# A change to a kernel

A Trainium2 kernel in Tile. Each change is traced through the code before it is run; then its result is given, and at the end why.

## The inputs

From the reference program:

~~~python
kernel_name = 'mk_decoder_postln_d2_seqx_r4_b2a90a'
~~~

The reference program's inputs, by name, type and shape:

~~~text
x: float32 [4, 512, 256]
ctx_1024: float32 [4, 64, 256]
mask_Bx1xSxS2_bf0: bool [4, 1, 512, 64]
L0_attn_W_qkv: float32 [256, 768]
L0_attn_b_qkv: float32 [768]
L0_attn_W_out: float32 [256, 256]
L0_attn_b_out: float32 [256]
L0_xattn_Wq: float32 [256, 256]
L0_xattn_bq: float32 [256]
L0_xattn_Wk: float32 [256, 256]
L0_xattn_bk: float32 [256]
L0_xattn_Wv: float32 [256, 256]
L0_xattn_bv: float32 [256]
L0_xattn_Wo: float32 [256, 256]
L0_xattn_bo: float32 [256]
L0_ffn_routing_W: float32 [8, 256]
L0_ffn_expert_bias: float32 [8]
L0_ffn_sW1: float32 [256, 128]
L0_ffn_sb1: float32 [128]
L0_ffn_sW2: float32 [128, 256]
L0_ffn_sb2: float32 [256]
L0_ffn_rW1: float32 [8, 256, 128]
L0_ffn_rb1: float32 [8, 128]
L0_ffn_rW2: float32 [8, 128, 256]
L0_ffn_rb2: float32 [8, 256]
L1_attn_W: float32 [768, 256]
L1_attn_b: float32 [768]
L1_xattn_q_w: float32 [256, 256]
L1_xattn_q_b: float32 [256]
L1_xattn_k_w: float32 [256, 256]
L1_xattn_k_b: float32 [256]
L1_xattn_v_w: float32 [256, 256]
L1_xattn_v_b: float32 [256]
L1_xattn_o_w: float32 [256, 256]
L1_xattn_o_b: float32 [256]
L1_ffn_w_router: float32 [256, 8]
L1_ffn_w1: float32 [8, 256, 512]
L1_ffn_w3: float32 [8, 256, 512]
L1_ffn_w2: float32 [8, 512, 256]
L1_ffn_sw1: float32 [256, 512]
L1_ffn_sw3: float32 [256, 512]
L1_ffn_sw2: float32 [512, 256]
~~~

## The kernel

This version passes the check below. Parts that the changes do not touch are left out, as marked.

~~~python
from contextlib import ExitStack
from itertools import cycle
import concourse.bass as bass
import concourse.tile as tile
from concourse import mybir
from concourse._compat import with_exitstack
from concourse.masks import make_identity
F32 = mybir.dt.float32
F32R = mybir.dt.float32r
BF16 = mybir.dt.bfloat16
U8 = mybir.dt.uint8
I32 = mybir.dt.int32
AF = mybir.ActivationFunctionType
ALU = mybir.AluOpType
AX = mybir.AxisListType
P = 128
B, S, D, H, DH = 4, 512, 256, 16, 16
SC = 64
NT = S // P
E0, H0 = 8, 128
E1, H1 = 8, 512
WIN = 64
EPS = 1e-5
NEG = -1e30
X0 = 0.45
LAG, WLEN = 0.2, (1.0, 1.0, 1.0, 0.6)
TP, WT = 1.05, (2.3, 3.3, 4.3, 5.3)
EL, DOWN, MT, ML = 1.0, 4, 0.0, 1.0
SH = ((0, 4.3, 0.5), (1, 5.3, 0.6))
ALIAS = {"x": "t"}
JT = (2 * B * S + E1 * (P - 1)) // P
STOP = None
@with_exitstack
def decoder_kernel(ctx: ExitStack, tc: tile.TileContext, a: dict, out: bass.AP):
    nc = tc.nc
    def bc(ap, axis, n):
        ap = ap.unsqueeze(axis)
        shape = list(ap.shape)
        shape[axis] = n
        return ap.to_broadcast(shape)
    cpool = ctx.enter_context(tc.tile_pool(name="const", bufs=1))
    act = ctx.enter_context(tc.tile_pool(name="acts", bufs=1))
    small = ctx.enter_context(tc.tile_pool(name="small", bufs=3))
    dram = ctx.enter_context(tc.tile_pool(name="dram", bufs=1, space=bass.MemoryType.DRAM))
    ps = {}
    def psum(name, **n_banks):
        if ps:
            ps["stack"].close()
        ps.update(n=n_banks, stack=ExitStack())
        ps["pool"] = ps["stack"].enter_context(
            tc.tile_pool(name=name, bufs=1, space=bass.MemoryType.PSUM, reuse_waits="tile")
        )
    def bank(name, dt=F32, tag="t"):
        tag = ALIAS.get(tag, tag) if "o" in ps["n"] else tag
        return ps["pool"].tile([P, 512], dt, tag=tag, name=name, bufs=ps["n"][tag])
    def banks(name, dt=F32):
        return ps["pool"].tile([P, 2, 512], dt, tag="s", name=name, bufs=ps["n"]["s"])
    ctx.callback(lambda: ps["stack"].close())
    psum("ps1", s=2, t=3, o=1)
    def load(name, pool=None, tag=None):
        t = (pool or cpool).tile(list(a[name].shape), F32, tag=tag or name, name=name + "_sb")
        nc.sync.dma_start(out=t, in_=a[name])
        return t
    def load_rows(name, pool=None, tag=None):
        t = (pool or cpool).tile(
            [P, a[name].shape[-1]], F32, tag=tag or name, name=name + "_sb"
        )
        nc.sync.dma_start(out=t, in_=a[name].partition_broadcast(P))
        return t
    def fl(ap):
        n = len(ap.shape) - 1
        if n == 1:
            return ap
        names = " ".join(f"a{i}" for i in range(n))
        return ap.rearrange(f"p {names} -> p ({names})")
    def slot(pool, tag, n, name):
        return pool.tile([P, 2, n], F32R, tag=tag, name=name)
    def staging(pool, tag, bufs):
        return lambda name: pool.tile([P, 1024], F32, tag=tag, name=name, bufs=bufs)
    def quarters(t):
        parts = cycle(t[:, i * 1024 : (i + 1) * 1024] for i in range(4))
        return lambda name: next(parts)
    def load_split(name, room, stage, off=0, eng="act"):
        shape = list(a[name].shape)
        n = 1
        for k in shape[1:]:
            n *= k
        src = a[name]
        if len(shape) > 2:
            names = " ".join(f"a{i}" for i in range(len(shape) - 1))
            src = src.rearrange(f"p {names} -> p ({names})")
        for o in range(0, n, 1024):
            m = min(1024, n - o)
            f = stage(f"{name}_f{o}")[:, :m]
            nc.sync.dma_start(out=f, in_=src[:, o : o + m])
            hi, lo = (room[:, i, off + o : off + o + m] for i in range(2))
            if eng == "act":
                nc.scalar.copy(hi, f)
            else:
                nc.vector.tensor_copy(hi, f)
            (nc.gpsimd if eng == "pool" else nc.vector).tensor_tensor(
                out=lo, in0=f, in1=hi.bitcast(F32), op=ALU.subtract
            )
        parts = [room[:, i, off : off + n] for i in range(2)]
        if len(shape) == 3:
            return tuple(v.rearrange("p (a b) -> p a b", a=shape[1]) for v in parts)
        if len(shape) == 4:
            return tuple(
                v.rearrange("p (a b c) -> p a b c", a=shape[1], b=shape[2]) for v in parts
            )
        return tuple(parts)
    def split(pool, shape, src, tag, name, bufs=2):
        hi = pool.tile(shape, F32R, tag=tag + "h", name=name + "h", bufs=bufs)
        lo = pool.tile(shape, F32R, tag=tag + "l", name=name + "l", bufs=bufs)
        nc.scalar.copy(hi, src)
        nc.vector.tensor_tensor(out=lo, in0=src, in1=hi.bitcast(F32), op=ALU.subtract)
        return hi, lo
    def mm3(o, terms, start=True, stop=True):
        n = len(terms)
        for i, ((lh, ll), (rh, rl)) in enumerate(terms):
            nc.tensor.matmul(o, lhsT=lh, rhs=rh, start=start and i == 0, stop=False)
            nc.tensor.matmul(o, lhsT=lh, rhs=rl, start=False, stop=False)
            nc.tensor.matmul(o, lhsT=ll, rhs=rh, start=False, stop=stop and i == n - 1)
    def part(hl, f):
        return f(hl[0]), f(hl[1])
    xs = [act.tile([P, NT, D], F32, tag=f"x{b}", name=f"x{b}") for b in range(B)]
    ident = cpool.tile([P, P], F32, tag="ident", name="ident")
    make_identity(nc, ident)
    ident_r = cpool.tile([P, P], F32R, tag="identr", name="identr")
    nc.vector.tensor_copy(ident_r, ident)
    ident_b = cpool.tile([P, P], BF16, tag="identb", name="identb")
    nc.vector.tensor_copy(ident_b, ident)
    tmp = xs[3][:, 0, :P]
    nc.gpsimd.memset(tmp, 0.0)
    nc.gpsimd.affine_select(
# ... lines 136 to 138 left out
    causal = cpool.tile([P, P], BF16, tag="causal", name="causal")
    nc.vector.tensor_copy(causal, tmp)
    wtmp = xs[3][:, 1, :SC]
    nc.gpsimd.memset(wtmp, 0.0)
    nc.gpsimd.affine_select(
# ... lines 144 to 150 left out
    window = cpool.tile([P, 1, SC], BF16, tag="window", name="window")
    nc.vector.tensor_copy(window[:, 0], wtmp)
    zero_b = cpool.tile([P, P], BF16, tag="zerob", name="zerob")
    nc.vector.memset(zero_b, 0.0)
    own = cpool.tile([P, 8], F32, tag="own", name="own")
# ... lines 156 to 164 left out
    tri = cpool.tile([P, 8, 8], F32, tag="tri", name="tri")
# ... lines 166 to 170 left out
    powc = cpool.tile([P, 2, 32], F32, tag="powc", name="powc")
    nc.gpsimd.memset(powc[:, 0], -0.5)
    nc.gpsimd.memset(powc[:, 1], 0.5)
    def transposed(b, pool, bias=None, q0=0, nq=NT, bufs=1, tag="t", name="x"):
        n = nq * P
        hi = pool.tile([P, 2, n], F32R, tag=f"{name}Th", name=f"{name}T{b}{q0}h", bufs=bufs)
        lo = pool.tile([P, 2, n], F32R, tag=f"{name}Tl", name=f"{name}T{b}{q0}l", bufs=bufs)
        per = min(2, 4 // nq)
        for c0 in range(0, 2, per):
            tp = bank(f"tp{name}{b}{q0}{c0}", tag=tag)
            cs = slice(c0, c0 + per)
            for c in range(c0, c0 + per):
                for q in range(nq):
                    o = (c - c0) * n + q * P
                    nc.tensor.transpose(
                        tp[:, o : o + P], xs[b][:, q0 + q, c * P : (c + 1) * P], ident
                    )
            tv = tp[:, : per * n].rearrange("p (c t) -> p c t", c=per)
# ... lines 189 to 192 left out
        if bias is not None:
            x = xs[b][:, q0 : q0 + max(nq, 2)] if nq > 1 else xs[b]
            nc.gpsimd.tensor_tensor(out=x, in0=x, in1=bc(bias, 1, x.shape[1]), op=ALU.add)
        return hi, lo
    def layernorm(b, y, final=False, name="", qs=range(NT)):
        name = f"{name}{b}{qs[0]}"
        mv = small.tile([P, NT, 2], F32, tag="mv", name=f"mv{name}")
        for q in qs:
            st = small.tile([P, 6], F32, tag="st", name=f"st{name}{q}")
            nc.vector.bn_stats(out=st, in_=y[:, q])
            nc.vector.bn_aggr(out=mv[:, q, :], in_=st)
        rs = small.tile([P, NT], F32, tag="rs", name=f"rs{name}")
        s = slice(qs[0], qs[-1] + 1)
        nc.vector.tensor_scalar_add(rs[:, s], mv[:, s, 1], EPS)
        nc.gpsimd.tensor_tensor(out=rs[:, s], in0=rs[:, s], in1=powc[:, 0, s], op=ALU.pow)
        for q in qs:
            nc.vector.tensor_scalar(
                out=xs[b][:, q], in0=y[:, q], scalar1=mv[:, q, 0:1], scalar2=rs[:, q : q + 1],
                op0=ALU.subtract, op1=ALU.mult,
            )
            if final:
                t = b * NT + q
                nc.sync.dma_start(out=out[t * P : (t + 1) * P, :], in_=xs[b][:, q])
    def residual(b, y):
        x = fl(xs[b]).rearrange("p (n k) -> p n k", n=2)
        nc.vector.tensor_tensor(out=x, in0=y, in1=x, op=ALU.add)
    def quarter(y, q):
        return y[:, q // 2, (q % 2) * D : (q % 2 + 1) * D]
    def top2(lg, n, name):
        g = w["gk"].tile([P, n, 8, 8], F32, tag="tk_g", name=f"tg{name}", bufs=1)
        e = w["gk"].tile([P, n, 8, 8], F32, tag="tk_e", name=f"te{name}", bufs=1)
        other, mine = bc(lg, 2, 8), bc(lg, 3, 8)
        nc.vector.tensor_tensor(out=g, in0=other, in1=mine, op=ALU.is_gt)
        nc.vector.tensor_tensor(out=e, in0=other, in1=mine, op=ALU.is_equal)
        nc.vector.tensor_tensor(out=e, in0=e, in1=bc(tri, 1, n), op=ALU.mult)
        nc.vector.tensor_add(g, g, e)
        m = small.tile([P, n, 8], F32, tag="tk_m", name=f"tm{name}", bufs=1)
        nc.vector.tensor_reduce(out=m, in_=g, op=ALU.add, axis=AX.X)
        nc.vector.tensor_scalar(out=m, in0=m, scalar1=2.0, scalar2=None, op0=ALU.is_lt)
        return m
    def router(b, xT, wr, name):
        p = bank(f"lg{name}{b}", tag="h")
        mm3(
            p[:8],
            [(part(wr, lambda v: v[:, kc, :]), part(xT, lambda v: v[:, kc, :])) for kc in range(2)],
        )
        t = w["gk"].tile([P, S], F32, tag="lgT", name=f"lgT{name}{b}")
        nc.scalar.copy(t[:8], p[:8])
        p = bank(f"lt{name}{b}", tag="h")
        for q in range(NT):
            nc.tensor.transpose(p[:, q * 8 : (q + 1) * 8], t[:8, q * P : (q + 1) * P], ident[:8, :8])
        return p[:, : NT * 8].rearrange("p (q e) -> p q e", q=NT)
    def run(g):
        for _ in g:
            pass
    def emit(*items):
        events, seen = [], set()
        for k, (t0, t1, g, n, *_) in enumerate(items):
            for i in range(n):
                events.append((t0 + (t1 - t0) * i / n, k, i + 1 == n))
        for t, k, last in sorted(events):
            g = items[k][2]
            if len(items[k]) > 4 and k not in seen:
                close(items[k][4])
            seen.add(k)
            next(g, None)
            if last:
                run(g)
    def self_attention(pool, early, wts, prepare):
        wqkv, bqkv, wout, bout = wts
        st = []
        for n in range(2):
            t = early.tile([P, 8, 2, 64], F32R, tag=f"st{n}", name=f"st{n}", bufs=1)
            nc.gpsimd.memset(t.bitcast(F32), 0.0)
            if n:
                nc.gpsimd.memset(t[:, :, :, 32:34].bitcast(F32), 1.0)
            st.append(t)
        nms = []
        for i in range(2):
            nm = pool.tile([P, NT, 2, 64], F32R, tag=f"nm{i}", name=f"nm{i}", bufs=1)
            nc.gpsimd.memset(nm.bitcast(F32), 0.0)
            nms.append(nm)
        VW = DH + 1
        vas = []
        for i in range(2):
            va = pool.tile([P, 16, (NT - 1) * VW + 32], F32, tag=f"va{i}", name=f"va{i}", bufs=1)
            nc.gpsimd.memset(va, 0.0)
            for q in range(NT):
                nc.gpsimd.memset(va[:, :, q * VW + DH], 1.0)
            vas.append(va)
        scale = (2 * D) ** -0.5
        def project(b, pr, res):
            toks = slice(2 * pr * P, 2 * (pr + 1) * P)
            xf = early.tile([P, 2, 2 * P], F32, tag="xf", name=f"xf{b}{pr}")
            nc.sync.dma_start(out=xf, in_=a["xT"][:, b, :, toks])
            xT = split(early, [P, 2, 2 * P], xf, "x0", f"x0{b}{pr}", bufs=1)
            if pr == 0:
                nc.sync.dma_start(
                    out=xs[b], in_=a["x"][b * S : (b + 1) * S].rearrange("(q p) d -> p q d", p=P)
                )
            yield
            vst = early.tile([P, 2, D], F32, tag="vst", name=f"vst{b}{pr}", bufs=1)
            fs = []
            pb = bank(f"pv{b}{pr}")
            for i in range(2):
# ... lines 298 to 310 left out
                f = early.tile([P, 2, H, DH], F32, tag="qkf", name=f"qkf{b}{pr}{i}", bufs=2)
                nc.vector.tensor_tensor(out=fl(f), in0=pa, in1=bqkv[:, :512], op=ALU.add)
                fs.append(f)
                yield
            nc.vector.tensor_tensor(
# ... lines 316 to 318 left out
            vd = dram.tile([2 * P, D], F32, tag="vd", name=f"vd{b}{pr}", bufs=2)
# ... lines 320 to 328 left out
            ts = [
                pool.tile([P, P, H], F32R, tag=f"T{n}", name=f"T{n}{b}{pr}", bufs=4)
                for n in range(2)
            ]
            for hc in range(2):
                cs = slice(8 * hc, 8 * hc + 8)
                for n in range(2):
# ... lines 336 to 354 left out
                    yield
            res["qk"].append([fl(t) for t in ts])
            if pr == 0:
                nc.gpsimd.tensor_tensor(out=xs[b], in0=xs[b], in1=bc(bout, 1, NT), op=ALU.add)
        def maxima(b, res, hl, pr):
            qT, kT = res["qk"][pr]
            h0 = hl * S
            m = small.tile([P, NT, 2], F32, tag="m", name=f"m{b}{pr}{hl}", bufs=4)
# ... lines 363 to 398 left out
        def products(b, res, hl, on):
# ... lines 400 to 402 left out
            for kbs in ((0,), (1,), (2, 3)):
# ... lines 404 to 406 left out
                for pr in range(2):
# ... lines 408 to 417 left out
                    pt = pool.tile([P, 2, S], F32, tag="p", name=f"p{b}{hl}{kbs[0]}{pr}", bufs=3)
                    nc.scalar.activation(pt[:, :, :n], sp[:, :, :n], AF.Exp, scale=scale)
                    for kb, o in zip(kbs, offs):
# ... lines 421 to 424 left out
                        )
                    pts.append(pt)
                for kb, o in zip(kbs, offs):
                    for q in range(NT):
# ... lines 429 to 438 left out
        def output(b, on):
            onv = on.rearrange("p (t c) -> p t c", c=H)
            ot = pool.tile([P, NT, H, DH], F32, tag="ot", name=f"ot{b}")
            for cg in range(4):
# ... lines 443 to 446 left out
                rz = small.tile([P, 4, NT], F32, tag="rz", name=f"rz{b}{cg}")
# ... lines 448 to 453 left out
            for q in range(0, NT, 2):
# ... lines 455 to 466 left out
                for i in range(2):
# ... lines 468 to 474 left out
                    )
                x = fl(xs[b][:, q : q + 2])
                nc.vector.tensor_tensor(out=x, in0=yp, in1=x, op=ALU.add)
                layernorm(b, xs[b], name="sa", qs=range(q, q + 2))
                yield
        res = [dict(qk=[]) for _ in range(B)]
        on = [None] * B
        def attend(b, hl):
            if hl == 0:
                on[b] = pool.tile([P, 4 * S], F32, tag="on", name=f"on{b}")
            yield from products(b, res[b], hl, on[b])
        def later(f, *args):
            yield from f(*args)
# ... lines 488 to 492 left out
        for b in range(B):
            for hl in range(4):
                t = b + hl / 4
                items.append((t, t + 0.25, attend(b, hl), 3))
                if t:
                    for pr in range(2):
                        items.append(
                            (t - 0.25, t - 0.01, later(maxima, b, res[b], hl, pr), 3)
                        )
            if b:
                for pr in range(2):
                    items.append(
                        (b - 0.95 + 0.3 * pr, b - 0.6 + 0.3 * pr, project(b, pr, res[b]), 7)
                    )
                items.append((b, b + 0.25, later(lambda b: output(b, on[b]), b - 1), 6))
                if STOP != 0:
                    items.append((b + X0, b + X0 + 0.4, cross_attention(b - 1, 0), 18))
                    items.append((b + X0 + 0.4, b + X0 + 0.8, cross_attention(b - 1, 2), 18))
        emit(*items)
        return output(B - 1, on[B - 1])
    def context_keys(pool, b, c, k, name):
        kd = []
        for n in range(2):
            t = pool.tile([P, 8, SC], F32R, tag=f"kd{n}", name=f"kd{name}{n}{b}{c}")
            nc.gpsimd.tensor_tensor(
                out=t, in0=bc(k[n][:, c, b * SC : (b + 1) * SC].bitcast(F32), 1, 8),
                in1=bc(own, 2, SC), op=ALU.mult,
            )
            kd.append(fl(t))
        return kd
    def context_values(pool, ctxT, wv, bv, name):
        vds = []
        for b in range(B):
            vd = pool.tile([P, 8, 2, DH + 1], F32, tag=f"vd{b}", name=f"vd{name}{b}", bufs=1)
            nc.gpsimd.memset(vd, 0.0)
            vp = bank(f"cv{name}{b}", tag="x")
            for i in range(2):
# ... lines 530 to 544 left out
                )
            vds.append(vd)
        return vds
    def context_attention(pool, b, q0, nq, qT, vd, mask, wo, name):
# ... lines 549 to 552 left out
        sx = pool.tile([P, nq, 80], F32R, tag="sx", name=f"sx{b_}")
        nc.gpsimd.tensor_copy(sx[:, :, :SC], mask)
        oT = [
            pool.tile([P, 2, n], F32R, tag=f"xT{i}", name=f"oT{b_}{i}") for i in ("h", "l")
        ]
        for c in range(2):
            kd = context_keys(pool, b, c, w["k"], b_)
            nb = f"{b_}{c}"
            mx = small.tile([P, nq, 8], F32, tag=f"mx{nq}", name=f"mx{nb}", bufs=2)
# ... lines 562 to 581 left out
            mT = pool.tile([P, n], F32R, tag="mT", name=f"mT{nb}")
            nc.scalar.copy(mT[:80], tp[:80, :n])
            yield
            pT = pool.tile([P, 4, n], F32, tag="pT", name=f"pT{nb}")
# ... lines 586 to 602 left out
            of = pool.tile([P, nq, P], F32, tag="of", name=f"of{nb}")
# ... lines 604 to 612 left out
            z = small.tile([P, 8 * nq], F32, tag=f"z{nq}", name=f"z{nb}")
# ... lines 614 to 628 left out
        for q in range(nq):
# ... lines 630 to 636 left out
            )
        x = fl(xs[b][:, q0 : q0 + nq])
        nc.vector.tensor_tensor(out=x, in0=yp[:, : nq * D], in1=x, op=ALU.add)
        yield
    def cross_attention(b, q0, nq=2):
        pool = w["lw"]
        n = nq * P
        m8 = pool.tile([P, nq, SC], U8, tag="m8", name=f"m8{b}{q0}")
# ... lines 645 to 647 left out
        mask = pool.tile([P, nq, SC], BF16, tag="mask", name=f"mask{b}{q0}")
# ... lines 649 to 651 left out
        qT = [pool.tile([P, 2, n], F32R, tag=f"q{i}", name=f"q{i}{b}{q0}") for i in ("h", "l")]
# ... lines 653 to 670 left out
        yield from context_attention(pool, b, q0, nq, qT, w["vd"][b], mask, w["wo0"], "a")
        layernorm(b, xs[b], name="xa", qs=range(q0, q0 + nq))
        yield
    def moe0(pool, b, w):
# ... lines 675 to 677 left out
        lg = small.tile([P, NT, E0], F32, tag="lg", name=f"lg0{b}")
        nc.vector.tensor_tensor(out=lg, in0=lp, in1=bc(w["br0"], 1, NT), op=ALU.add)
        m = top2(lg, NT, f"a{b}")
        new = lambda n: small.tile([P, NT, E0], F32, tag="sp_" + n, name=f"sp{n}{b}", bufs=1)
# ... lines 682 to 702 left out
        cf = small.tile([P, NT, E0], F32, tag="cf", name=f"cf{b}", bufs=2)
# ... lines 704 to 708 left out
        cs = w["gk"].tile([P, NT, 64], F32R, tag="cs", name=f"cs{b}", bufs=1)
# ... lines 710 to 718 left out
        cT = w["gk"].tile([P, S], F32R, tag="cT", name=f"cT{b}", bufs=1)[:64]
# ... lines 720 to 732 left out
        def down(hT, e_):
            for q in range(NT):
                tok = slice(q * P, (q + 1) * P)
                mm3(
                    quarter(yp, q),
                    [(part(hT, lambda v: v[:, tok]), part(w["w2a"], lambda v: v[:, e_, :]))],
                    start=False, stop=e_ == E0 and q % 2 == 1,
                )
        prev = None
        for e_ in range(E0 + 1):
# ... lines 743 to 750 left out
            hf = pool.tile([P, S], F32, tag="hf", name=f"hf{b}{e_}", bufs=2)
# ... lines 752 to 756 left out
            hi = pool.tile([P, S], F32R, tag="hTh", name=f"hTh{b}{e_}", bufs=2)
            lo = pool.tile([P, S], F32R, tag="hTl", name=f"hTl{b}{e_}", bufs=2)
# ... lines 759 to 767 left out
        residual(b, yp)
        layernorm(b, xs[b], name="m0")
        yield
    def query_softmax_attention(pool, b, w):
# ... lines 772 to 774 left out
        for n in range(2):
            hi = pool.tile([P, 2, S], F32R, tag=f"qk{n}h", name=f"qk{n}h{b}", bufs=1)
            lo = pool.tile([P, 2, S], F32R, tag=f"qk{n}l", name=f"qk{n}l{b}", bufs=1)
            for c in range(2):
# ... lines 779 to 794 left out
                yield
            qk.append((hi, lo))
        qT, kT = qk
        vh = pool.tile([P, NT, D], F32R, tag="v1h", name=f"v1h{b}", bufs=1)
        vl = pool.tile([P, NT, D], F32R, tag="v1l", name=f"v1l{b}", bufs=1)
        pr = pool.tile([P, 2, NT, S], F32R, tag="pr", name=f"pr{b}", bufs=1)
        ph, pl = pr[:, 0], pr[:, 1]
        for j in range(NT):
# ... lines 803 to 811 left out
            v = pool.tile([P, D], F32, tag="v1", name=f"v1{b}{j}", bufs=1)
# ... lines 813 to 821 left out
            mx = small.tile([P, 1], F32, tag="m1", name=f"m1{b}{j}")
            nc.vector.tensor_reduce(out=mx, in_=sp, op=ALU.max, axis=AX.X, negate=True)
            nc.vector.tensor_scalar_mul(mx, mx, 1.0 / D)
            z = small.tile([P, 1], F32, tag="z1", name=f"z1{b}{j}")
            pf = pool.tile([P, S], F32, tag="pf", name=f"pf{b}{j}", bufs=2)
# ... lines 827 to 836 left out
        for q in range(NT):
# ... lines 838 to 845 left out
            )
            nc.vector.tensor_tensor(out=xs[b][:, q], in0=yp[:, :D], in1=xs[b][:, q], op=ALU.add)
            yield
        layernorm(b, xs[b], name="l1")
        yield
    def rotated(pool, p, bias, rope, which, name):
        t = pool.tile([P, 2, H, 2, 8], F32, tag="of", name=f"wx{name}")
        x, u = t[:, 0], t[:, 1]
        nc.vector.tensor_tensor(out=fl(x), in0=p, in1=bias, op=ALU.add)
        w = pool.tile([P, H, 2, 8], F32, tag="mT", name=f"ww{name}")
# ... lines 856 to 872 left out
    def window_attention(b):
# ... lines 874 to 885 left out
        qT = [pool.tile([P, 2, P], F32R, tag=f"q{i}", name=f"wq{i}{b}") for i in ("h", "l")]
# ... lines 887 to 889 left out
        yield from context_attention(pool, b, 0, 1, qT, w["vd"][b], window, w["co"], "b")
        layernorm(b, xs[b], name="wa")
        yield
    def gates(b, xT, w, m_all, cw_all):
        lg = small.tile([P, NT, E1], F32, tag="lg", name=f"lg1{b}")
# ... lines 895 to 898 left out
        mx = small.tile([P, NT], F32, tag="rmx", name=f"rmx{b}")
# ... lines 900 to 907 left out
    def shared_expert(pool, b, xT, w):
# ... lines 909 to 911 left out
        def down(hT, fc):
            for q in range(NT):
                tok = slice(q * P, (q + 1) * P)
                mm3(
                    quarter(yp, q),
                    [(part(hT, lambda v: v[:, tok]), part(w["s2"], lambda v: v[:, fc, :]))],
                    start=False, stop=fc == 3 and q % 2 == 1,
                )
        prev = None
        for fc in range(4):
# ... lines 922 to 931 left out
            sg = pool.tile([P, S], F32, tag="hf", name=f"sg{b}{fc}", bufs=2)
            nc.scalar.activation(sg, h1, AF.Silu)
            nc.vector.tensor_tensor(out=sg, in0=h3, in1=sg, op=ALU.mult)
            hi = pool.tile([P, S], F32R, tag="hTh", name=f"gTh{b}{fc}", bufs=2)
            lo = pool.tile([P, S], F32R, tag="hTl", name=f"gTl{b}{fc}", bufs=2)
# ... lines 937 to 945 left out
        residual(b, yp)
        nc.sync.dma_start(out=rows(acc, b), in_=xs[b])
        yield
    def dispatch(pool, gk, wp, c, m, cw):
        n = B * NT
        keep = ("gs", "src", "dst", "eid")
        new = lambda shape, name, dt=F32: (wp if name in keep else pool).tile(
            [P] + shape, dt, tag="d_" + name, name="d_" + name
# ... lines 954 to 960 left out
        nc.tensor.matmul(pt[:, : n * E1], lhsT=c["before"], rhs=fl(mb), start=True, stop=True)
# ... lines 962 to 971 left out
            out=g, in0=bc(inc[:, n - 1], 2, 16), in1=bc(c["k16"], 1, E1), op=ALU.is_gt
        )
        ct, st, en = new([E1], "ct"), new([E1], "st"), new([E1], "en")
        nc.vector.tensor_reduce(out=ct, in_=g, op=ALU.add, axis=AX.X)
        g8 = new([E1, E1], "g8")
        nc.vector.tensor_tensor(out=g8, in0=bc(ct, 1, E1), in1=tri, op=ALU.mult)
        nc.vector.tensor_reduce(out=st, in_=g8, op=ALU.add, axis=AX.X)
        nc.vector.tensor_tensor(out=en, in0=st, in1=ct, op=ALU.add)
        ge = new([JT, E1], "ge")
        nc.vector.tensor_tensor(
            out=ge, in0=bc(c["j"], 2, E1), in1=bc(en, 1, JT), op=ALU.is_ge
        )
        ef, eid = new([JT], "ef"), new([JT], "eid", I32)
        nc.vector.tensor_reduce(out=ef, in_=ge, op=ALU.add, axis=AX.X)
        nc.vector.tensor_scalar_min(eid, ef, float(E1 - 1))
        pos = new([n, E1], "pos")
        nc.vector.tensor_tensor(out=pos, in0=inc, in1=pre, op=ALU.add)
        nc.vector.tensor_tensor(out=pos, in0=pos, in1=inc0(c, tot, new), op=ALU.subtract)
        nc.vector.tensor_scalar_mul(st, st, float(P))
        nc.vector.tensor_tensor(out=pos, in0=pos, in1=bc(st, 1, n), op=ALU.add)
        ta, tb = new([n, E1], "ta"), new([n, E1], "tb")
        nc.vector.tensor_scalar(
            out=ta, in0=m, scalar1=-8192.0, scalar2=8192.0, op0=ALU.mult, op1=ALU.add
        )
        nc.vector.tensor_tensor(out=ta, in0=ta, in1=pos, op=ALU.add)
        nc.vector.tensor_tensor(out=tb, in0=pos, in1=m, op=ALU.mult)
        ps_ab = new([2, n], "pab")
        nc.vector.tensor_reduce(out=ps_ab[:, 0], in_=ta, op=ALU.min, axis=AX.X)
        nc.vector.tensor_reduce(out=ps_ab[:, 1], in_=tb, op=ALU.max, axis=AX.X)
        vals = new([2, 2, n], "vals")
        for i, t in enumerate((ta, tb)):
            nc.vector.tensor_tensor(out=t, in0=t, in1=bc(ps_ab[:, i], 2, E1), op=ALU.is_equal)
            nc.gpsimd.tensor_tensor(out=t, in0=t, in1=cw, op=ALU.mult)
            nc.vector.tensor_reduce(out=vals[:, 1, i], in_=t, op=ALU.add, axis=AX.X)
            nc.gpsimd.tensor_scalar(
                out=vals[:, 0, i], in0=c["t16"], scalar1=float(P), scalar2=c["lane1"],
                op0=ALU.mult, op1=ALU.add,
            )
        pi, li, ti = new([2, n], "pi", I32), new([2, n], "li", I32), new([2, n], "ti", I32)
        nc.vector.tensor_copy(pi, ps_ab)
        nc.vector.tensor_scalar(out=li, in0=pi, scalar1=P - 1, scalar2=None, op0=ALU.bitwise_and)
        nc.vector.tensor_scalar(
            out=ti, in0=pi, scalar1=7, scalar2=None, op0=ALU.logical_shift_right
        )
        lf, tf = new([2, n], "lf"), new([2, n], "tf")
        nc.vector.tensor_copy(lf, li)
        nc.vector.tensor_copy(tf, ti)
        tab = bank("d_tab")
        for i in range(2):
            for t0 in range(0, n, 8):
                ts = slice(t0, t0 + 8)
                ln = gk.tile([P, 8, P], F32, tag=("gTh", "gTl")[t0 // 8], name=f"d_ln{i}{t0}", bufs=1)
                oh = pool.tile([P, 8, JT], F32, tag="d_oh", name=f"d_oh{i}{t0}", bufs=1)
                rv = pool.tile([P, 8, 2, JT], F32, tag="d_rv", name=f"d_rv{i}{t0}", bufs=2)
                nc.vector.tensor_tensor(
                    out=oh, in0=bc(c["j"], 1, 8), in1=bc(tf[:, i, ts], 2, JT), op=ALU.is_equal
                )
                for v in range(2):
                    nc.gpsimd.tensor_tensor(
                        out=rv[:, :, v], in0=oh, in1=bc(vals[:, v, i, ts], 2, JT), op=ALU.mult
                    )
                nc.vector.tensor_tensor(
                    out=ln, in0=bc(c["l128"], 1, 8), in1=bc(lf[:, i, ts], 2, P), op=ALU.is_equal
                )
                for u in range(8):
                    nc.tensor.matmul(
                        tab[:, : 2 * JT], lhsT=ln[:, u], rhs=fl(rv[:, u]),
                        start=i + t0 + u == 0, stop=(i, t0, u) == (1, n - 8, 7),
                    )
        tv = new([2, JT], "tv")
        nc.vector.tensor_copy(fl(tv), tab[:, : 2 * JT])
        pd = new([JT], "pd")
        dr, gs = tv[:, 0], new([JT], "gs")
        nc.vector.tensor_copy(gs, tv[:, 1])
        src, dst = new([JT], "src", I32), new([JT], "dst", I32)
        nc.vector.tensor_scalar(
            out=src, in0=dr, scalar1=-1.0, scalar2=0.0, op0=ALU.add, op1=ALU.max
        )
        nc.vector.tensor_scalar(
            out=pd, in0=dr, scalar1=0.0, scalar2=c["spare"], op0=ALU.is_equal, op1=ALU.mult
        )
        nc.vector.scalar_tensor_tensor(
            out=dst, in0=dr, scalar=-1.0, in1=pd, op0=ALU.add, op1=ALU.add
        )
        return src, dst, gs, eid
    def inc0(c, tot, new):
        t = new([B * NT, E1], "tot")
        nc.vector.tensor_copy(t, tot)
        return t
    def expert_tile(pool, j, xd, acc, src, dst, gs, eid, w):
        e = nc.values_load(
            eid[0:1, j : j + 1], engines=[mybir.EngineType.PE], min_val=0, max_val=E1 - 1,
            skip_runtime_bounds_check_because="it is a sum of ones, at most 7 by the minimum",
        )
        own_w = lambda t: t[:, bass.ds(e, 1)]
        xg = pool.tile([P, D], F32, tag="xg", name=f"xg{j}", bufs=3)
        nc.gpsimd.indirect_dma_start(
            out=xg, out_offset=None, in_=xd,
            in_offset=bass.IndirectOffsetOnAxis(ap=src[:, j : j + 1], axis=0),
        )
        tp = bank(f"xt{j}")
        for k in range(2):
            nc.tensor.transpose(tp[:, k * P : (k + 1) * P], xg[:, k * P : (k + 1) * P], ident)
        xt = split(pool, [P, 2, P], tp[:, : 2 * P].rearrange("p (k t) -> p k t", k=2), "xt", f"xt{j}")
        hp = [bank(f"hp{j}{n}", tag="h") for n in range(2)]
        for n in range(2):
            mm3(
                hp[n],
                [
                    (part(xt, lambda v: v[:, k]), part(w[("e1", "e3")[n]][k], lambda v: fl(own_w(v))))
                    for k in range(2)
                ],
            )
        sg = pool.tile([P, H1], F32, tag="esg", name=f"esg{j}", bufs=2)
        nc.scalar.activation(sg, hp[0], AF.Silu)
        nc.vector.tensor_tensor(out=sg, in0=hp[1], in1=sg, op=ALU.mult)
        yield
        ht = bank(f"ht{j}")
        for k in range(4):
            nc.tensor.transpose(ht[:, k * P : (k + 1) * P], sg[:, k * P : (k + 1) * P], ident)
        hT = pool.tile([P, 4, P], F32, tag="ehT", name=f"ehT{j}", bufs=DOWN)
        nc.scalar.copy(fl(hT), ht)
        yield
        yp = bank(f"ey{j}")
        for k in range(4):
            nc.tensor.matmul(
                yp[:, :D], lhsT=hT[:, k], rhs=fl(own_w(w["e2"][k // 2])[:, :, k % 2]),
                start=k == 0, stop=k == 3,
            )
        y = pool.tile([P, D], F32, tag="ye", name=f"ye{j}", bufs=2)
        nc.scalar.activation(y, yp[:, :D], AF.Copy, scale=gs[:, j : j + 1])
        nc.gpsimd.indirect_dma_start(
            out=acc, out_offset=bass.IndirectOffsetOnAxis(ap=dst[:, j : j + 1], axis=0),
            in_=y, in_offset=None, compute_op=ALU.add,
        )
        yield
    def dump():
        for b in range(B):
            nc.sync.dma_start(
                out=out[b * S : (b + 1) * S].rearrange("(q p) d -> p q d", p=P), in_=xs[b]
            )
    w = {}
    stacks = {}
    def open_pool(name, side):
        stacks[name] = ExitStack()
        return stacks[name].enter_context(
            tc.tile_pool(name=name, bufs=1, side=side, reuse_waits="tile")
        )
    def close(*names):
        for name in names:
            stacks.pop(name).close()
    def selectors(pool, stage):
        w["sel"] = pool.tile([P, 4 * P], F32R, tag="sel", name="sel")
        f = stage("sel_f")[:, : 4 * P]
        nc.sync.dma_start(out=f, in_=a["sel"])
        nc.scalar.copy(w["sel"], f)
    def expert_weights(n):
        e8 = lambda pool, tag, n, dt: pool.tile([P, E1, n], dt, tag=tag, name=tag)
        pool = open_pool(f"e{n}", "left")
        if n == 2:
            w["e2"] = [pool.tile([P, E1, 2, D], F32, tag=f"e2{k}", name=f"e2{k}") for k in range(2)]
            for k in range(2):
                for e in range(0, E1, 2):
                    nc.sync.dma_start(out=w["e2"][k][:, e : e + 2], in_=a["g2"][k, :, e : e + 2])
            return
        los = [e8(pool, f"e{n}l{k}", H1, F32R) for k in range(2)]
        for k in range(2):
            for e in range(0, E1, 2):
                nc.sync.dma_start(
                    out=los[k][:, e : e + 2].bitcast(F32), in_=a[f"g{n}"][k, :, e : e + 2]
                )
        yield
        pool = open_pool(f"e{n}h", "left")
        his = [e8(pool, f"e{n}h{k}", H1, F32R) for k in range(2)]
        w[f"e{n}"] = list(zip(his, los))
        for k, (hi, lo) in enumerate(w[f"e{n}"]):
            for e in range(E1):
                nc.scalar.copy(hi[:, e], lo[:, e].bitcast(F32))
                (nc.gpsimd if e % 2 else nc.vector).tensor_tensor(
                    out=lo[:, e], in0=lo[:, e].bitcast(F32), in1=hi[:, e].bitcast(F32), op=ALU.subtract
                )
                if e % 2:
                    yield
    def context_setup(wp, which):
        t = wp.tile([P, 2, 2, D], F32, tag="pT", name=f"ctx{which}")
        ctxT, wk = t[:, 0], t[:, 1]
        wv = wp.tile([P, 2, D], F32, tag="xTh", name=f"cwv{which}")
        rows = wp.tile([P, 2, D], F32, tag="qh", name=f"cb{which}")
        for v, n in ((ctxT, "ctxT"), (wk, ("wk0", "ck")[which]), (wv, ("wv0", "cv")[which])):
            nc.sync.dma_start(out=v, in_=a[n])
        bv, bk = rows[:, 0], rows[:, 1]
        nc.sync.dma_start(out=bv, in_=a[("bv0", "bcv")[which]].partition_broadcast(P))
        kh = wp.tile([P, 2, B * SC], F32R, tag="kh", name=f"kh{which}")
        kl = wp.tile([P, 2, B * SC], F32R, tag="kl", name=f"kl{which}")
# ... lines 1166 to 1197 left out
    def output_biases(pool, stage, f):
        b2 = pool.tile([P, D], F32R, tag="b2", name="b2")
        one = load("first", stage)
        nc.sync.dma_start(out=f[:64, :D], in_=a["b2"])
        h = stage.tile([P, D], F32R, tag="v1", name="b2_h")
# ... lines 1203 to 1213 left out
        return b2
    lw = w["lw"] = open_pool("lw", "left")
    early = open_pool("p1b", "right")
    pool = open_pool("p1a", "right")
    wqkv = load_split("wqkv", slot(early, "wqkv", 1536, "wqkv"), staging(pool, "p", 3))
    bqkv = load_rows("bqkv", early)
    wout = load_split("wout", slot(pool, "wout", 512, "wout"), staging(pool, "p", 3))
    bout = load_rows("bout", early)
    def prepare():
        context_setup(lw, 0)
        for n in ("wq0", "wo0"):
            w[n] = load_split(n, slot(lw, n[:2], 512, n), staging(lw, "pT", 1))
        w["bq0"], w["bo0"] = load("bq0", lw), load_rows("bo0", lw, tag="bo")
        selectors(lw, staging(lw, "pT", 1))
        yield
# ... lines 1229 to 1235 left out
    if STOP == 1:
# ... lines 1237 to 1239 left out
        return dump()
    keep = open_pool("keep", "right")
    mw = open_pool("mw", "right")
    wk = open_pool("wk", "right")
    gk = w["gk"] = open_pool("gk", "right")
    stage = quarters(open_pool("stage", "right").tile([P, 4096], F32, tag="f", name="stage1"))
    w["w1a"] = load_split("w1a", slot(mw, "w1", 2304, "w1a"), stage)
# ... lines 1247 to 1249 left out
    w["b1a"], w["b2"] = load("b1a", gk), output_biases(gk, gk, stage("b2_f"))
    w["sel2"] = gk.tile([P, 9], F32R, tag="sel2", name="sel2")
    f = stage("sel2_f")[:, :9]
    nc.sync.dma_start(out=f, in_=a["sel2"])
    nc.scalar.copy(w["sel2"], f)
    close("stage")
    emit(
        (0.0, 0.5, cross_attention(B - 1, 0), 18), (0.5, 1.0, cross_attention(B - 1, 2), 18),
        (0.0, 1.0, moe0(wk, 0, w), 22),
    )
    close("lw")
    qp = open_pool("qp", "left")
    stage = quarters(qp.tile([P, 4096], F32, tag="pr", name="stage2"))
    w["wqk1"] = load_split("wqk1", slot(qp, "wqk1", 1024, "wqk1"), stage)
    w["wv1"] = load_split("wv1", slot(qp, "wv1", 512, "wv1"), stage)
    w["bqk1"], w["bv1"] = load("bqk1", qp), load_rows("bv1", qp)
    items = [(b, b + 1, moe0(wk, b, w), 22) for b in range(1, B)]
    if STOP == 2:
        emit(*items)
        close("gk", "wk", "mw", "keep", "qp")
        return dump()
    items += [
        (b + 1 + LAG, b + 2 + LAG, query_softmax_attention(qp, b, w), 14) for b in range(B - 1)
    ]
    last = query_softmax_attention(qp, B - 1, w)
    if STOP == 3:
        emit(*items)
        run(last)
        close("gk", "wk", "mw", "keep", "qp")
        return dump()
    ww = w["ww"] = open_pool("ww", "right")
    c = {n: load(n, gk) for n in ("k16", "j", "t16", "lane1", "spare", "l128")}
    m_all = gk.tile([P, B * NT, E1], F32, tag="m_all", name="m_all")
    cw_all = gk.tile([P, B * NT, E1], F32, tag="cw_all", name="cw_all")
    xd = dram.tile([B * S, D], F32, tag="xd", name="xd")
    acc = dram.tile([B * S + P, D], F32, tag="acc", name="acc")
    rows = lambda t, b: t[b * S : (b + 1) * S].rearrange("(q p) d -> p q d", p=P)
    zero = wk.tile([P, S], F32, tag="hf", name="zero", bufs=2)[:, :D]
    nc.gpsimd.memset(zero, 0.0)
    nc.sync.dma_start(out=acc[B * S :], in_=zero)
    def prepare_windows():
        w["bco"], w["bcq"] = load_rows("bco", ww), load_rows("bcq", ww)
        w["rope"] = load("rope", ww)
        stage = staging(ww, "pT", 1)
        selectors(ww, stage)
        context_setup(ww, 1)
        w["cq"] = load_split("cq", slot(ww, "wq", 512, "cq"), stage)
        w["co"] = load_split("co", slot(ww, "wo", 512, "co"), stage)
        w["wr1"] = load_split("wr1", slot(ww, "wr1", 16, "wr1"), stage)
        yield
    def prepare_shared():
        stage = staging(ww, "pT", 1)
        r1, r2 = slot(mw, "w1", 2304, "s13"), slot(mw, "w2", 2304, "s2")
        for n, r, o in (("s1", r1, 0), ("s3", r1, 1024), ("s2", r2, 0)):
            w[n] = load_split(n, r, stage, off=o, eng="pool")
            yield
    def after_attention(b):
        yield from window_attention(b)
        if STOP is None:
            nc.sync.dma_start(out=rows(xd, b), in_=xs[b])
            xT = transposed(b, gk, bufs=1, tag="h", name="g")
            yield
            gates(b, xT, w, m_all, cw_all)
            yield
    def shared(b):
        yield from shared_expert(wk, b, transposed(b, wk, bufs=1, tag="h", name="e"), w)
    items.append((TP, TP + 0.1, prepare_windows(), 1))
    items.append((4.01, 4.02, prepare_shared(), 3))
    items += [(WT[b], WT[b] + WLEN[b], after_attention(b), 17) for b in range(B)]
    items += [(t, t + ln, shared(b), 9) for b, t, ln in SH]
    items.append((B + LAG, B + 1 + LAG, last, 14))
    items.append((B + 1 + LAG, B + 1 + LAG + EL, expert_weights(1), 9, "qp"))
    emit(*items)
    if STOP == 4:
        close("ww", "gk", "wk", "mw", "keep", "e1h", "e1")
        return dump()
    close("ww")
    psum("ps4", s=1, t=4, h=2)
    hk = open_pool("hk", "right")
    bf = hk.tile([P, P], F32, tag="before", name="before_f")
    nc.sync.dma_start(out=bf, in_=a["before"])
    c["before"] = hk.tile([P, P], BF16, tag="beforeb", name="before_b")
    nc.vector.tensor_copy(c["before"], bf)
    c["ones"] = hk.tile([P, P], BF16, tag="onesb", name="ones_b")
    nc.vector.memset(c["ones"], 1.0)
    more = expert_weights(3)
    next(more)
    src, dst, gs, eid = dispatch(hk, gk, keep, c, m_all, cw_all)
    close("hk", "gk")
    emit((MT, MT + ML, more, 8), (0, 1, shared(2), 9), (1, 2, shared(3), 9))
    close("wk", "mw")
    psum("ps5", t=4, h=4)
    run(expert_weights(2))
    tk = open_pool("tk", "right")
    stages = [expert_tile(tk, j, xd, acc, src, dst, gs, eid, w) for j in range(JT)]
    for j in range(JT + DOWN):
        for d in (0, 1, DOWN):
            if 0 <= j - d < JT:
                next(stages[j - d])
    for b in range(B):
        nc.sync.dma_start(out=xs[b], in_=rows(acc, b))
        layernorm(b, xs[b], final=True, name="fin")
    close("tk", "keep", "e2", "e3h", "e3", "e1h", "e1")
def _layouts(i):
    import numpy as np
    i = {k: np.asarray(v) for k, v in i.items()}
    f = np.float32
    def rows(w):
        return w.reshape(2, P, -1).transpose(1, 0, 2)
    o = {}
    x = i["x"].reshape(B * S, D)
    o["x"] = x
    o["xT"] = x.reshape(B, S, 2, P).transpose(3, 0, 2, 1)
    n = "L0_attn_"
    o["wqkv"] = i[n + "W_qkv"].reshape(2, P, H, 3, DH).transpose(1, 0, 3, 2, 4).reshape(P, 2, 3 * D)
    o["bqkv"] = i[n + "b_qkv"].reshape(H, 3, DH).transpose(1, 0, 2).reshape(1, 3 * D)
    o["wout"] = rows(i[n + "W_out"])
    o["bout"] = i[n + "b_out"][None]
    o["ctxT"] = i["ctx_1024"].reshape(B * SC, 2, P).transpose(2, 1, 0)
    o["mask"] = i["mask_Bx1xSxS2_bf0"].reshape(B, S, SC)
    n = "L0_xattn_"
    for c in "qkvo":
        o[f"w{c}0"] = rows(i[f"{n}W{c}"].T)
    for c in "qk":
        o[f"b{c}0"] = i[f"{n}b{c}"].reshape(2, P).T
    for c in "vo":
        o[f"b{c}0"] = i[f"{n}b{c}"][None]
    n = "L0_ffn_"
    o["wr0"] = rows(i[n + "routing_W"].T)
    o["br0"] = i[n + "expert_bias"][None]
    w1 = np.concatenate([i[n + "rW1"], i[n + "sW1"][None]])
    o["w1a"] = w1.reshape(E0 + 1, 2, P, H0).transpose(2, 1, 0, 3)
    o["b1a"] = np.concatenate([i[n + "rb1"], i[n + "sb1"][None]]).T
    o["w2a"] = np.concatenate([i[n + "rW2"], i[n + "sW2"][None]]).transpose(1, 0, 2)
    b2 = np.concatenate([i[n + "rb2"]] * 3 + [i[n + "sb2"][None]] * 2)
    o["b2"] = np.concatenate([b2, np.zeros((64 - len(b2), D), f)])
    first = np.ones((64, 1), f)
    first[16:24] = first[25:26] = 0
    o["first"] = first
    sel, sel2 = np.zeros((P, 4, P), f), np.zeros((P, 9), f)
    for h in range(8):
        cols = slice(h % 2 * SC, (h % 2 + 1) * SC)
        sel[:SC, h // 2, cols] = np.eye(SC)
        sel[[SC + h, SC + 8 + h], h // 2, cols] = 1
    for e in range(E0):
        sel2[[e, E0 + e], e] = 1
    sel2[24:26, E0] = 1
    o["sel"], o["sel2"] = sel.reshape(P, -1), sel2
    w, bias = i["L1_attn_W"].T, i["L1_attn_b"]
    o["wqk1"] = rows(w[:, : 2 * D])
    o["bqk1"] = bias[: 2 * D].reshape(4, P).T
    o["wv1"] = rows(w[:, 2 * D :])
    o["bv1"] = bias[None, 2 * D :]
    n = "L1_xattn_"
    for c in "qkvo":
        o["c" + c] = rows(i[f"{n}{c}_w"].T)
        o["bc" + c] = i[f"{n}{c}_b"][None]
    half = DH // 2
    freqs = (f(1.0) / f(10000.0) ** (np.arange(half, dtype=f) / f(half))).astype(f)
    ang = np.arange(P, dtype=f)[:, None] * freqs[None, :]
    cs = np.stack([np.cos(ang), np.sin(ang)], 1).astype(f)
    o["rope"] = np.stack([cs, np.concatenate([cs[:SC], cs[:SC]])], 1)
    n = "L1_ffn_"
    o["wr1"] = rows(i[n + "w_router"])
    for c in "13":
        o["g" + c] = i[f"{n}w{c}"].reshape(E1, 2, P, H1).transpose(1, 2, 0, 3)
        o["s" + c] = rows(i[f"{n}sw{c}"])
    o["g2"] = i[n + "w2"].reshape(E1, 2, 2, P, D).transpose(1, 3, 0, 2, 4)
    o["s2"] = i[n + "sw2"].reshape(4, P, D).transpose(1, 0, 2)
    lane = np.arange(P, dtype=f)
    row = lambda v: np.broadcast_to(np.asarray(v, f), (P, len(v)))
    o["k16"] = row(np.arange(16) * P)
    o["t16"] = row(np.arange(B * NT))
    o["j"] = row(np.arange(JT))
    o["l128"] = row(lane)
    o["lane1"] = lane[:, None] + 1
    o["spare"] = lane[:, None] + (B * S + 1)
    o["before"] = (lane[:, None] < lane[None, :]).astype(f)
    return {k: np.ascontiguousarray(v) for k, v in o.items()}
def kernel(**inputs):
    import concourse.bacc as bacc
    import numpy as np
    from concourse.bass_utils import run_bass_kernel_spmd
    nc = bacc.Bacc("TRN2", target_bir_lowering=False, num_devices=1)
    arrays, aps = {}, {}
    for name, v in _layouts(inputs).items():
        arrays[f"in_{name}"] = v
        aps[name] = nc.dram_tensor(
            f"in_{name}", v.shape, mybir.dt.from_np(v.dtype), kind="ExternalInput"
        ).ap()
    out = nc.dram_tensor("out_0", (B * S, D), F32, kind="ExternalOutput").ap()
# ... lines 1441 to 1445 left out
~~~

## The check

Each version is built for the chip and then run in the instruction-level simulator with its race detector on. The run must end, and the outputs must be finite and agree with the reference within bounds. A version can fail by a data race, a semaphore race, a deadlock, NaN or inf, wrong values, a read of memory that it has not written, or a refusal by the build. The simulator fills memory that was never written with NaN and refuses most reads of bytes that still belong to an earlier tile. Tile gives a tile its slot at its first write; tiles of one tag take their slots in the order in which the code first writes them, while other ready work may be reordered; a deadlock over slots is found when the kernel is built. The race detector takes semaphore waits and drains, with what follows from them, as order. Queue order serves between TensorE's matmuls and transposes, except in the row-tile case below; on another engine it does not order a compute instruction's write after an earlier compute instruction's read, whatever the distance. It also counts as data races, when nothing orders them, two engines on one PSUM bank and 32-partition quadrant, reads included; two matmuls from different row tiles of one tiling mode into one bank and quadrant; and two Pool instructions in which different Q7 cores both read or both write the same 16 partitions, the cores being counted from each operand's start partition. A wait on an engine's compute instruction covers its earlier compute instructions. Most reads of SBUF or PSUM bytes last written under another tensor's name are refused, padding included.

## Change 1, to the kernel above

~~~diff
--- before.py
+++ after.py
@@ -25,7 +25,8 @@
 X0 = 0.45
 LAG, WLEN = 0.2, (1.0, 1.0, 1.0, 0.6)
 TP, WT = 1.05, (2.3, 3.3, 4.3, 5.3)
-EL, DOWN, MT, ML = 1.0, 4, 0.0, 1.0
+EL, DOWN, MT, ML = 1.0, 4, 0.5, 1.3
+GATHER = 2
 SH = ((0, 4.3, 0.5), (1, 5.3, 0.6))
 ALIAS = {"x": "t"}
 JT = (2 * B * S + E1 * (P - 1)) // P
@@ -1058,17 +1059,19 @@
         t = new([B * NT, E1], "tot")
         nc.vector.tensor_copy(t, tot)
         return t
-    def expert_tile(pool, j, xd, acc, src, dst, gs, eid, w):
+    def expert_tile(tk, xgs, j, xd, acc, src, dst, gs, eid, w):
         e = nc.values_load(
             eid[0:1, j : j + 1], engines=[mybir.EngineType.PE], min_val=0, max_val=E1 - 1,
             skip_runtime_bounds_check_because="it is a sum of ones, at most 7 by the minimum",
         )
         own_w = lambda t: t[:, bass.ds(e, 1)]
-        xg = pool.tile([P, D], F32, tag="xg", name=f"xg{j}", bufs=3)
+        xg = xgs[:, j % NT]
         nc.gpsimd.indirect_dma_start(
             out=xg, out_offset=None, in_=xd,
             in_offset=bass.IndirectOffsetOnAxis(ap=src[:, j : j + 1], axis=0),
         )
+        yield
+        pool = tk[0]
         tp = bank(f"xt{j}")
         for k in range(2):
             nc.tensor.transpose(tp[:, k * P : (k + 1) * P], xg[:, k * P : (k + 1) * P], ident)
@@ -1336,16 +1339,23 @@
     next(more)
     src, dst, gs, eid = dispatch(hk, gk, keep, c, m_all, cw_all)
     close("hk", "gk")
+    tk = []
+    xgs = act.tile([P, NT, D], F32, tag="x0", name="xgs")
+    stages = [expert_tile(tk, xgs, j, xd, acc, src, dst, gs, eid, w) for j in range(JT)]
+    for j in range(GATHER):
+        next(stages[j])
     emit((MT, MT + ML, more, 8), (0, 1, shared(2), 9), (1, 2, shared(3), 9))
     close("wk", "mw")
     psum("ps5", t=4, h=4)
     run(expert_weights(2))
-    tk = open_pool("tk", "right")
-    stages = [expert_tile(tk, j, xd, acc, src, dst, gs, eid, w) for j in range(JT)]
+    tk.append(open_pool("tk", "right"))
     for j in range(JT + DOWN):
+        if GATHER <= j + 2 < JT:
+            next(stages[j + 2])
         for d in (0, 1, DOWN):
             if 0 <= j - d < JT:
                 next(stages[j - d])
+    xs[0] = act.tile([P, NT, D], F32, tag="x0", name="rf")
     for b in range(B):
         nc.sync.dma_start(out=xs[b], in_=rows(acc, b))
         layernorm(b, xs[b], final=True, name="fin")
~~~

### Trace

1. The diff by hunk.
 - Constants: `MT, ML` go from 0.0, 1.0 to 0.5, 1.3, and `GATHER = 2` is new.
 - `expert_tile`: it takes `tk` (a list) and `xgs`. `xg` becomes `xgs[:, j % NT]` instead of a tile of tag "xg" with `bufs=3`. A `yield` follows the gather, and `pool = tk[0]` follows that.
 - Main body: `xgs` is a [P, 4, 256] F32 tile of `act`, tag "x0". Two gathers are issued before the `emit` with `shared(2)` and `shared(3)`. The pool "tk" is appended later, and the loop issues the gather of `j + 2` ahead of the other stages. `xs[0]` is then rebound to a new "x0" tile named "rf".

2. Python order and generator counts. `expert_tile` now has yields after the gather, after the `sg` multiply, after the `hT` copy and after the scatter: four. JT = (2·4·512 + 8·127)//128 = (4096 + 1016)//128 = 39.
 - Stages 0 and 1 get their first `next` before `emit`.
 - Trip j=0: `2 <= 2 < 39`, so stage 2 gathers; then d=0 takes stage 0 to its second yield.
 - Trip j=1: stage 3 gathers, stage 1 takes its second part, stage 0 its third.
 - Trip j=4: stage 6 gathers, stage 4 second, stage 3 third, stage 0 fourth.
 - Trip j=20: gather 22, second 20, third 19, fourth 16.
 - Trip j=36: gather 38, the last. At j=37, 39 < 39 is false. At j=38, stage 38 runs its second part, at j=39 its third, at j=42 its fourth.
 Each stage gets exactly four `next` calls, so no StopIteration arises and every scatter is emitted.

3. Is `tk[0]` read while the list is empty? The two early calls stop at the yield before `pool = tk[0]`. The second part first runs in the loop, after `tk.append(open_pool("tk", "right"))`. Closed.

4. Who still uses the old `xs[0]` when `xgs` takes its slot? With `bufs=1`, an access of the old tile emitted after the first gather could be a slot cycle. `SH = ((0, 4.3, 0.5), (1, 5.3, 0.6))` puts `shared(0)` and `shared(1)` in the earlier `emit`. `shared(0)` ends with `residual(b, yp)` and `nc.sync.dma_start(out=rows(acc, b), in_=xs[b])`. The items after `xgs` are `more`, `shared(2)` and `shared(3)`, and the printed lines of the shared path use `xs[b]` with b=2 and 3. `dispatch` precedes the gathers in the code, with a few of its lines left out. The gather's first write must wait for the release of the old tile, which depends on all its accessors, including the DMA into `acc`. That wait points only backwards in code order, so no cycle comes from it.

5. Is `xd` complete at the early gathers? `after_attention` issues `nc.sync.dma_start(out=rows(xd, b), in_=xs[b])` for each of the four b in the earlier `emit`. Nothing writes `xd` afterwards. The Trainium skill, page "DMA: Bandwidth & Descriptors", says a DMA reading what another wrote needs the first one's completion semaphore; `xd` is a tracked DRAM tile, and the dependency is recorded on it as for any other. `src` is kept at 0 or above by `op1=ALU.max`, and its upper side is unchanged by the diff.

6. Where do `src`, `dst`, `gs` and `eid` live across `close("hk", "gk")`? `keep = ("gs", "src", "dst", "eid")` selects `wp`, which is the pool `keep`, closed at the very end. Both early gathers and both early `values_load` calls read live tiles. Closed.

7. Slots of `xgs`. Gather j+2 writes quarter (j+2) % 4, last read by the transposes of stage j-2.
 - j=0: writes quarter 2, fresh; stage 0 reads quarter 0 and gather 1 holds quarter 1.
 - j=2: gather 4 writes quarter 0 after stage 0's transposes, emitted in trip 0.
 - j=36: gather 38 writes quarter 2, last read by stage 34.
 The read and the write lie in one tile, so the write after read is recorded with its wait on the TensorE transposes. If tracking were coarser than a quarter, each gather would wait for earlier transposes, which are all emitted before it; that costs time only. Each quarter is fully written, 128 rows of 256 floats, before the two transposes read columns 0–127 and 128–255.

8. Is the operand legal? The gather's destination has partitions in dim 0 and a contiguous 1024-byte run per partition inside the row of 4096 bytes. It has no later dim that steps partitions, and there is one index per partition in `src[:, j : j + 1]`, as before. SBUF is its memory and GpSimd its issuer, the engine named for indirect DMAs.

9. The accumulates into `acc`. Could an early stage scatter before `shared(2)` writes its rows? The scatter is in the fourth part, first run in trip 4, after the `emit`. The early part only reads `xd`. The order of plain writes and accumulates on `acc` is untouched.

10. Registers. `values_load` on PE gives `e`, used in the second and fourth parts. Formerly stages j-4 to j were live, 5 values; now j-4 to j+2, 7 values. The Trainium skill does not give the number of TensorE sequencer registers. Two more is small growth, though this stays a residual risk of a build refusal. Each `e` is its own value, so an older stage does not read a newer expert.

11. `MT, ML`. `more` has had one `next`. Eight yields remain (2 values of k times 4 odd e), and n=8 events run from 0.5 to 1.64, with `run(g)` on the last. `open_pool("e3h", "left")` happens at 0.5 rather than 0.0. The stack sides are then the same: e1, e1h, e3 on the left; keep, mw, wk on the right. `run(expert_weights(2))` opens e2 after all of it, so the close order at the end, e2, e3h, e3, holds. `w["e3"]` is complete before the loop.

12. Space. `xgs` and `rf` are 4·256·4 = 4096 bytes in the existing "x0" slot, the same size as `x0`. "tk" loses 3·1024 bytes. No total grows. PSUM is untouched: the early part calls no `bank`, so nothing straddles `psum("ps5", t=4, h=4)`.

13. The end. `xs[0] = act.tile(..., name="rf")` first gets `nc.sync.dma_start(out=xs[b], in_=rows(acc, b))`, covering all [P, 4, 256]. The write waits for the release of `xgs`, whose last accessors are stage 38's transposes; those do not depend on `rf`. `layernorm` reads `xs[0]` by the new handle. Without the rebinding the old handle would have been stale; that line closes it.

14. Weighing. No certain fault was found. The riskiest new access is the gather into the reused "x0" slot, closed by `SH` placing `shared(0)` in the earlier `emit` and by the rebinding to "rf". What remains is the longer life of the PE registers and the unprinted lines. The version is expected to pass.

Verdict before the run: it passes the check (chance of passing: 86 in 100).

### Result

The version passed the check.

## Why change 1 passed

A near version deadlocked:

~~~text
DeadlockException: Deadlock detected!
Tile xgs_8951 (needed by I-8957, InstDMACopy from kernel.py::1069) is waiting for a slot of tag 'x0' of pool 'acts' (bufs=1); all of that tag's slots are held by x0_69.
If the tiles on a line above must be live at the same time, raise bufs= for their tag or give some of them another tag.
  line 1450, in kernel: with tile.TileContext(nc, schedule_with_timeline_sim=True) as tc:
~~~

From that version to this one:

~~~diff
--- before.py
+++ after.py
@@ -1356,4 +1356,5 @@
             if 0 <= j - d < JT:
                 next(stages[j - d])
+    xs[0] = act.tile([P, NT, D], F32, tag="x0", name="rf")
     for b in range(B):
         nc.sync.dma_start(out=xs[b], in_=rows(acc, b))
~~~

The change could most easily have broken at the one slot of tag "x0" in `acts`. `xgs` needs it at the first gather, while the old `x0` must have no accessor traced later that depends on that gather. The last uses of the old tile lie in the earlier `emit`, since `SH` puts `shared(0)` there. Its last printed access is the `rows(acc, b)` store. The one later use would be the final loop, and `xs[0] = act.tile([P, NT, D], F32, tag="x0", name="rf")` turns that use into a new tile.

Without that line, `nc.sync.dma_start(out=xs[b], in_=rows(acc, b))`, `layernorm` and the output store for b=0 access the old `x0`. A tile is released only after all its accessors. That final load also needs the scatters into `acc`, which need the gathers, and these need the slot. The message shows this: `xgs_8951`, needed by an `InstDMACopy`, waits for 'x0' at bufs=1, "held by x0_69".

The deciding rule is that same-tag tiles share `bufs` slots and a release depends on every accessor. It comes from Tile's allocation, and the message shows the slot held. Within `xgs`, gather j+2 rewrites the quarter that stage j-2 transposed two trips earlier, so recorded waits point backwards.

On a chip. No chip run of this version is shown, and a pass in the simulator leaves that open.

The trace in hindsight. Steps 4 and 13 decided it: old accesses end before the first gather, and the later ones go to "rf". Step 4 names "a slot cycle" as a possible consequence; step 13 says only that the handle "would have been stale", and the near run shows the deadlock. The recounts hold: four parts per stage, 39 stages, gather 38 in trip 36, eight remaining yields with the last event at 0.5 + 1.3·7/8 = 1.6375. Step 4 rests partly on left-out lines of `dispatch` and `shared_expert`, and step 10 left the register count open; the pass settles both for the build.

To carry over. When a new tile takes over a tag with bufs=1, list every access of the old tile traced after the new one's first write, including a final loop through a stored handle. Where such an access depends on the new tile's work, as here, the slot is never released; it can then go to a freshly made tile, as here, or `bufs=` can be raised or another tag given, as the message says.
